# A change to a kernel

A Trainium2 kernel in raw Bass. Each change is traced through the code before it is run; then its result is given, and at the end why.

## The inputs

The reference program's inputs, by name, type and shape:

~~~text
L0_attn_hidden: float32 [4, 1024, 256]
L0_attn_Wq: float32 [256, 256]
L0_attn_Wk: float32 [256, 256]
L0_attn_Wv: float32 [256, 256]
L0_attn_Wo: float32 [256, 256]
L0_ffn_gate_w: float32 [8, 256]
L0_ffn_lb_bias: float32 [8]
L0_ffn_expert_gate_w: float32 [8, 128, 256]
L0_ffn_expert_up_w: float32 [8, 128, 256]
L0_ffn_expert_down_w: float32 [8, 256, 128]
L0_ffn_shared_gate_w: float32 [256, 256]
L0_ffn_shared_up_w: float32 [256, 256]
L0_ffn_shared_down_w: float32 [256, 256]
~~~

## The kernel

This version passes the check below. Parts that the changes do not touch are left out, as marked.

~~~python
from contextlib import ExitStack
import concourse.bass as bass
from concourse import mybir
F32 = mybir.dt.float32
F32R = mybir.dt.float32r
I32 = mybir.dt.int32
BF16 = mybir.dt.bfloat16
ALU = mybir.AluOpType
ACT = mybir.ActivationFunctionType
AX = mybir.AxisListType
P = 128
D = 256
# ... lines 13 to 20 left out
E = 8
# ... lines 22 to 35 left out
def layer(nc, x, wqkvo, wgate, bias, wffn, identity, consts, out):
    T = x.shape[0]
    NT = T // P
    NG = T // GT
    GPB = 1024 // GT
    XC = 8
    NS = wffn.shape[1] - E
# ... lines 43 to 45 left out
    EW = 4
    at, NCONST = constants(T)
    with ExitStack() as ctx:
        def sb(name, shape, dt=F32):
            return ctx.enter_context(nc.sbuf_tensor(name, shape, dt))
        def sem(name):
            return ctx.enter_context(nc.semaphore(name))
# ... lines 53 to 84 left out
        onesf = sb("onesf", [P, P])
# ... lines 86 to 88 left out
        wfraw = sb("wfraw", [P, NS + EW, 6 * P])
        cst = sb("cst", [P, NCONST])
        before = sb("before", [P, P], BF16)
# ... lines 92 to 104 left out
        counts = sb("counts", [P, 4, E])
        tile_e, tile_w = sb("tile_e", [P, NTS]), sb("tile_w", [P, NTS])
        tile_ei, tile_row = sb("tile_ei", [P, NTS + 2], I32), sb("tile_row", [P, NTS], I32)
        zin = sb("zin", [P, 4, ZR])
        h1 = sb("h1", [P, 2, 2, P])
        dest_f, dest = sb("dest_f", [P, 4]), sb("dest", [P, 4], I32)
        bdflat = bd[:, :, :, :].rearrange("p a b c -> p (a b c)")
        wF = [bdflat[:, h * 8192:h * 8192 + (E + NS) * 6 * P].rearrange("p (e c) -> p e c", e=E + NS) for h in range(2)]
        wAflat = wA[:, :, :, :, :].rearrange("p a w k c -> p (a w k c)")
        raw_of = [wfraw[:, NS + e, :] for e in range(EW)] + [
            f(wAflat[:, c:c + 6 * P]) for c in (0, 6 * P, 2048, 2048 + 6 * P)]
        z1 = wAflat[:, 0:2 * 2 * D].rearrange("p (b a c) -> p b a c", b=2, a=2)
        hT = wAflat[:, 2048:2048 + 2 * 2 * P].rearrange("p (b a c) -> p b a c", b=2, a=2)
        ps = ctx.enter_context(nc.psum_tensor("ps", [P, 8, 512], F32))
        S = [ps[:, 2 * i:2 * i + 2, :] for i in range(2)]
        yo = wfraw[:, :, :].rearrange("p e c -> p (e c)")[:, 0:4 * D].rearrange("p (b c) -> p b c", b=4)
        hf = o[:, 0, :, :].rearrange("p b c -> p (b c)").rearrange("p (e c) -> p e c", e=2)
        sg = y
        hh = [bdflat[:, 8192 * e + 7680:8192 * (e + 1)].rearrange("p (a c) -> p a c", a=2) for e in range(NS)]
        ya = [v[:, :, :, :, :].rearrange("p a t h c -> p (a t h c)")[:, 0:K * TPG * D].rearrange(
            "p (j t d) -> p j t d", j=K, t=TPG) for v in (vt, vm)]
        ya += [wfraw[:, :, :].rearrange("p e c -> p (e c)")[:, c:c + K * TPG * D].rearrange(
            "p (j t d) -> p j t d", j=K, t=TPG) for c in (4 * D, 4 * D + K * TPG * D)]
        table = [probs[:, i, 0:NTS * E].rearrange("p (t e) -> p t e", e=E) for i in range(2)]
        esc = probs[:, 0, 640:640 + NT * E].rearrange("p (t e) -> p t e", e=E)
        token_sum = probs[:, 0, 896:896 + NT]
        wsum = probs[:, 1, 640:640 + E]
        few = probs[:, 1, 704:704 + E * NT].rearrange("p (e k) -> p e k", e=E)
        def const(name):
            return cst[:, at[name][0]:at[name][0] + at[name][1]]
        kTflat = kT[:, :, :, :, :, :].rearrange("p a b k c q -> p (a b k c q)")
        s_zt = [sem(f"zT_loaded_{i}") for i in range(5)]
        zt_places = [qy[:, 0], qy[:, 1]] + [flat[:, c:c + 2 * KT * GT].rearrange("p (a k c) -> p a k c", a=2, k=KT)
                                            for flat, c in ((kTflat, 0), (kTflat, 1024), (wAflat, 3072))]
        zt_order = [g % 2 for g in range(GA)] + [(g - GA) % 5 for g in range(GA, NG)]
        zt_of = [(zt_places[n], s_zt[n], 16 * (zt_order[:g].count(n) + 1)) for g, n in enumerate(zt_order)]
        PV, RT, BANK_A, BANK_B = 4, 5, 6, 7
        pv = ps[:, PV, 0:HPT * 2 * VC].rearrange("p (a b) -> p a b", a=HPT)
        s_x = [sem(f"x_loaded_{i}") for i in range(XC)]
        s_w2 = sem("weights_vo_loaded")
# ... lines 145 to 150 stand in the diff
        s_v1 = sem("ones_beside_v")
        s_wA = sem("attention_weights_split")
        s_wAl = sem("attention_weights_lo")
        s_bd0 = sem("bd_zeroed")
        s_bn = [sem(f"bn_stats_{i}_ready") for i in range(2)]
        s_st = [sem(f"mean_var_{i}_ready") for i in range(2)]
        s_ve = [sem(f"var_eps_{i}_ready") for i in range(2)]
        s_rs = [sem(f"rstd_{i}_ready") for i in range(2)]
        s_yz = [sem("y_ready"), sem("z_ready")]
        s_yTp, s_yTh, s_yTl = sem("yT_in_psum"), sem("yT_hi"), sem("yT_lo")
        s_qp, s_qh, s_ql = sem("q_in_psum"), sem("q_hi"), sem("q_lo")
        s_kp, s_kh, s_kl = sem("k_in_psum"), sem("k_hi"), sem("k_lo")
        s_vp, s_v = sem("v_in_psum"), sem("v_copied")
        s_halo = sem("key_halo_copied")
        s_bd = [sem("bd_loaded_0"), sem("bd_loaded_1")]
        s_S, s_R, s_RT = sem("scores_in_psum"), sem("block_maxima"), sem("maxima_transposed")
        s_nm, s_nh, s_nl = sem("neg_max"), sem("neg_max_hi"), sem("neg_max_lo")
        s_mr = [sem("mrow_loaded_0"), sem("mrow_loaded_1")]
        s_M, s_P = sem("scores_shifted"), sem("probs_ready")
        s_pv, s_rd, s_o = sem("pv_in_psum"), sem("denominators"), sem("o_ready")
        s_oTp, s_oTh, s_oTl = sem("oT_in_psum"), sem("oT_hi"), sem("oT_lo")
        s_wo, s_x2 = sem("attention_out_in_psum"), sem("x2_ready")
        s_zTp, s_zTh, s_zTl = sem("zT_in_psum"), sem("zT_hi"), sem("zT_lo")
        s_lgp, s_lg = sem("logits_in_psum"), sem("logits_ready")
        s_zst = sem("zT_stored")
        s_tok = sem("tokens_numbered")
        s_rk, s_cum, s_sl, s_ix, s_sc = (sem("ranking_step"), sem("places_in_psum"), sem("slot_step"),
                                         sem("slots_ready"), sem("rows_scattered"))
        s_cnt, s_fo, s_fill, s_tab, s_tw = (sem("counts_in_psum"), sem("fill_places"), sem("tiles_filled"),
                                            sem("tile_table"), sem("tile_weights"))
        s_zin, s_ysc = [sem(f"rows_loaded_{i}") for i in range(4)], [sem(f"rows_out_{i}") for i in range(4)]
        s_T, s_zh, s_zl = sem("rows_transposed"), sem("rows_hi"), sem("rows_lo")
        s_g1, s_s1, s_h1 = sem("tile_gate_up"), sem("tile_silu"), sem("tile_hidden")
        s_hT, s_hTh, s_hTl = sem("hidden_transposed"), sem("hiddenT_hi"), sem("hiddenT_lo")
        s_d1, s_y1, s_ds, s_df = sem("tile_out"), sem("tile_scaled"), sem("tile_places"), sem("tile_places_float")
        s_ya = [sem(f"expert_rows_{i}") for i in range(4)]
        s_yy, s_cb = sem("expert_rows_together"), sem("expert_rows_added")
        s_wG = sem("router_weights_split")
        s_esc = sem("router_scores")
        s_rt, s_cs, s_tot = sem("routing_step"), sem("column_sums"), sem("totals_in_psum")
# ... lines 191 to 195 left out
        w_copy = nc.dram_tensor("w_copy", (P, E - EW, 6 * P), F32, kind="Internal").ap()
# ... lines 197 to 199 left out
        def wait_apart(eng, s, value):
            if not isinstance(value, int):
                value = eng.to_reg(value)
                eng.wait_ge(s_w, 16)
            eng.wait_ge(s, value)
        def after(eng, s, value):
            if not isinstance(value, int) or value > 0:
                eng.wait_ge(s, value)
        def sweep(eng, step, prologue, epilogue):
            prologue()
            for g in range(4):
                step(g, g // 2, g % 2, min(g, 3), 2)
            with eng.Fori(2, NG // 2 - 1) as i:
                step(2 * i, i, 0, 3, 2)
                step(2 * i + 1, i, 1, 3, 2)
            step(NG - 2, NG // 2 - 1, 0, 3, 1)
            step(NG - 1, NG // 2 - 1, 1, 3, 0)
            epilogue()
        def sweep_tiles(eng, tile, begin=None):
            def eight(q, first, last):
                if begin:
                    begin(q)
                for m in range(8):
                    tile(q, m, first, last)
            eight(0, True, False)
            with eng.Fori(1, NTS // 8 - 1) as q:
                eight(q, False, False)
            eight(NTS // 8 - 1, False, True)
        def later(q, m, d):
            return 8 * q + m + d, 2 * q + (m + d) // 4, (m + d) % 4
        XPC = NT // XC
        with nc.Block() as block:
            @block.sync
            def _(eng):
                xv = x.rearrange("(t p) d -> p t d", p=P)
                eng.dma_start(xs[:, 0:XPC, :], xv[:, 0:XPC, :]).then_inc(s_x[0], 16)
                eng.dma_start(identf[:, :], identity).then_inc(s_id, 16)
                eng.dma_start(wraw[:, 0:1024], wqkvo[:, 0:1024]).then_inc(s_w, 16)
                eng.dma_start(wraw[:, 1024:2048], wqkvo[:, 1024:2048]).then_inc(s_w2, 16)
                eng.dma_start(graw[:, :, :], wgate).then_inc(s_const, 16)
                eng.dma_start(biasb[:, :], bias.partition_broadcast(P)).then_inc(s_const, 16)
                eng.dma_start(cst[:, :], consts).then_inc(s_const, 16)
# ... lines 242 to 256 stand in the diff
                        eng.dma_start(
                            f(bd[HD * h:HD * h + HD, par, :, WIN * h:WIN * h + WIN]),
                            f(qT[HD * h:HD * h + HD, :, :, :]).rearrange("p a k (b c) -> p (a k b) c", c=WIN)
                        ).then_inc(s_bd[par], 16)
                def load_mrow(b, pb):
                    eng.wait_ge(s_nl, b + 1)
                    eng.dma_start(f(mrow[:, pb, :]).rearrange("h (a c) -> h a c", c=32),
                                  f(negs[:, pb, :])).then_inc(s_mr[pb], 16)
                def store_zt(G):
                    eng.wait_ge(s_zTl, G + 1)
                    eng.wait_ge(s_zTh, G + 1)
                    dst = zT_dram[G] if isinstance(G, int) else zT_dram[bass.ds(G, 1), :, :].rearrange("o p c -> p (o c)")
                    eng.dma_start(dst, f(zT[:, :, :, :]).rearrange("p a k c -> p (a k c)")).then_inc(s_zst, 16)
                def step(g, half, par, old, ahead):
# ... lines 271 to 282 stand in the diff
                            eng.wait_ge(s_ql, g + 2)
                            eng.wait_ge(s_qh, g + 2)
                            load_bd(g + 1, 1 - par, range(0, 5))
                        if n == 1 and ahead:
                            load_bd(g + 1, 1 - par, range(5, 8))
                        if n == 2 and old >= 2:
                            store_zt(g - 2)
                def prologue():
                    eng.wait_ge(s_bd0, 2)
                    eng.wait_ge(s_ql, 1)
                    eng.wait_ge(s_qh, 1)
                    load_bd(0, 0, range(8))
                    load_mrow(0, 0)
                def epilogue():
                    eng.wait_ge(s_S, BPG * NG)
                    eng.wait_ge(s_zst, 32)
                    for g in range(2):
                        eng.dma_start(f(qy[:, g, :, :, :]).rearrange("p a k c -> p (a k c)"), zT_dram[g]).then_inc(s_zt[g], 16)
                    store_zt(NG - 2)
                    store_zt(NG - 1)
                    eng.wait_ge(s_zst, 16 * NG)
                sweep(eng, step, prologue, epilogue)
                eng.wait_ge(s_setup, 1)
                eng.wait_ge(s_fo, 1)
                for e in range(E):
                    row = eng.value_load(fill_at[0:1, e:e + 1], min_val=0, max_val=E * REGION - P)
                    eng.dma_start(z_slots[bass.ds(row, P), :], fill[:, :]).then_inc(s_fill, 16)
                eng.dma_start(z_slots[E * REGION:E * REGION + P, :], fill[:, :]).then_inc(s_fill, 16)
                eng.wait_ge(s_fill, 16 * (E + 1))
                eng.wait_ge(s_sc, 64 * NG)
                eng.wait_ge(s_tab, 1)
                row_regs = [eng.alloc_register(f"row_{m}") for m in range(8)]
                def rows_of(q):
                    eng.load(row_regs, tile_row[0:1, bass.ds(8 * q, 8)])
                def load_rows(q8, m8, first, last):
                    t, q, m = later(q8, m8, 0)
                    row = eng.snap(row_regs[m8], min_val=0, max_val=E * REGION)
                    read = (t - 3, 2 * (t - 3)) if isinstance(t, int) else (eng.to_reg(t - 3), eng.to_reg(2 * (t - 3)))
                    after(eng, s_T, read[0])
                    after(eng, s_df, read[1])
                    eng.dma_start(zin[:, m, :], z_slots[bass.ds(row, P), :]).then_inc(s_zin[m], 16)
# ... lines 324 to 345 left out
            def _(eng):
# ... lines 347 to 365 left out
                chain(eng.memset(onesf[:, :], 1.0))
# ... lines 367 to 378 left out
                chain(eng.tensor_copy(before[:, :], const("before")))
# ... lines 380 to 403 left out
                def expert_lo(e):
                    eng.wait_ge(s_wFh, e + 1)
                    eng.tensor_tensor(wF[1][:, e, :], raw_of[e], f(wF[0][:, e, :]), ALU.subtract).then_inc(s_wFl, 1)
# ... lines 407 to 435 left out
            def _(eng):
# ... lines 437 to 441 left out
                def bank(n):
                    return ps[:, n, :].rearrange("p (a c) -> p a c", a=2)
# ... lines 444 to 485 left out
                def maxima_T(b, n):
# ... lines 487 to 489 left out
                    eng.transpose(ps[0:32, RT, 0:P], rmax[:, (n or 0) % 2, :], identf[:, :]).then_inc(s_RT, 1)
# ... lines 491 to 506 left out
                def oT_of(G, par):
                    eng.wait_ge(s_o, 2 * BPG * (G + 1))
                    for n in range(BPG):
                        mm = eng.transpose(ps[:, BANK_B, n * P:(n + 1) * P], o[:, par, n, :], identf[:, :])
                    mm.then_inc(s_oTp, 1)
                def wo_of(G):
                    eng.wait_ge(s_oTl, G + 1)
                    for t in range(TPG):
                        for c in range(2):
                            mm = product(bank(BANK_B)[:, t, :], lambda a: oT[:, a, c, 2 * t:2 * t + 2, :].rearrange("p b q -> p (b q)"),
                                         lambda b: wA[:, b, 3, c, :], c == 0, c == 1)
                    mm.then_inc(s_wo, 1)
                def zT_of(G, par):
                    eng.wait_ge(s_x2, TPG * (G + 1))
                    eng.wait_ge(s_yz[1], TPG * (G + 1))
                    transposes(z[:, par], BANK_B, s_zTp)
                def logits_of(G):
                    eng.wait_ge(s_zTl, G + 1)
                    for t in range(TPG):
                        for k in range(KT):
                            for a in range(2):
                                mm = eng.matmul(ps[:, BANK_B, 16 * t:16 * t + 16], zT[:, a, k, t * P:(t + 1) * P],
# ... lines 529 to 531 left out
                def places_of(G):
                    eng.wait_ge(s_rk, 10 * G + 8)
                    one = [sel[:, bass.ds(TPG * G + t, 1), :].rearrange("p o e -> p (o e)") for t in range(TPG)]
                    out = [ps[:, RT, 256 + E * t:256 + E * (t + 1)] for t in range(TPG)]
# ... lines 536 to 591 left out
                def prologue():
# ... lines 593 to 596 left out
                    k_of(0, BANK_B)
# ... lines 598 to 615 left out
                                         lambda b: zt_of[g][0][:, b, k, :], k == 0, k == KT - 1)
                    mm.then_inc(s_gu, 1)
                def down(i):
                    e = i % NS
                    eng.wait_ge(s_hl, i + 1)
                    after(eng, s_acc, i - 1)
                    for t in range(TPG):
                        mm = product(bank(2 + e)[:, t, :], lambda a: hh[e][:, a, t * P:(t + 1) * P],
                                     lambda b: wF[b][:, E + e, 4 * P:6 * P], True, True)
                    mm.then_inc(s_yd, 1)
                def epilogue():
                    eng.wait_ge(s_nm, BPG * NG)
                    places_of(NG - 3)
                    pv_of(BPG * NG - 1, 1, BPG - 1, True)
                    eng.wait_ge(s_wSl, 1)
                    gate_up(0)
                    eng.wait_ge(s_zTl, NG - 1)
                    oT_of(NG - 1, 1)
                    gate_up(1)
                    wo_of(NG - 1)
                    down(0)
                    eng.wait_ge(s_x2, TPG * NG)
                    logits_of(NG - 2)
                    gate_up(2)
                    eng.wait_ge(s_lg, NG - 1)
                    zT_of(NG - 1, 1)
                    eng.wait_ge(s_ix, NG - 2)
                    places_of(NG - 2)
                    down(1)
                    gate_up(3)
                    logits_of(NG - 1)
                    down(2)
                    gate_up(4)
                    eng.wait_ge(s_ix, NG - 1)
                    places_of(NG - 1)
                    down(3)
                    gate_up(5)
                    eng.wait_ge(s_ix, NG)
                    eng.matmul(ps[:, RT, 288:288 + E], onesb[:, :], seen[:, :], start=True, stop=True).then_inc(s_cnt, 1)
                sweep(eng, step, prologue, epilogue)
# ... lines 656 to 664 stand in the diff
                def weights(e, a, c0, c1):
                    return wF[a][:, bass.ds(e, 1), c0:c1].rearrange("p o c -> p (o c)")
                def rows_T(t, q, m):
                    eng.wait_ge(s_zin[m], 16 * (q + 1))
                    after(eng, s_zl, t - 1)
                    for k in range(KT):
                        mm = eng.transpose(ps[:, 4 + m % 2, k * P:(k + 1) * P], zin[:, m, k * P:(k + 1) * P], identf[:, :])
                    mm.then_inc(s_T, 1)
                def tile_gate_up(t, q, m, reg):
                    e = eng.snap(expert_regs[reg], min_val=0, max_val=E - 1)
                    eng.wait_ge(s_zl, t + 1)
                    after(eng, s_h1, t - 1)
                    for k in range(KT):
                        mm = product(ps[:, m % 2, 0:2 * P], lambda a: z1[:, m % 2, a, k * P:(k + 1) * P],
                                     lambda b: weights(e, b, 2 * k * P, 2 * (k + 1) * P), k == 0, k == KT - 1)
# ... lines 680 to 685 stand in the diff
                    e = eng.snap(expert_regs[reg], min_val=0, max_val=E - 1)
                    eng.wait_ge(s_hTl, t + 1)
                    if isinstance(t, int) and t < 2:
                        eng.wait_ge(s_acc, NS * GA - 1 + t)
                    after(eng, s_y1, t - 1)
                    product(ps[:, 2 + m % 2, 0:D], lambda a: hT[:, m % 2, a, :],
                            lambda b: weights(e, b, 4 * P, 6 * P), True, True).then_inc(s_d1, 1)
                def tile(q, m, first, last):
                    if not (last and m >= 6):
                        rows_T(*later(q, m, 2))
                    if not (last and m == 7):
                        tile_gate_up(*later(q, m, 1), m + 2)
# ... lines 698 to 704 stand in the diff
                eng.wait_ge(s_wFl, E)
                experts_of(0)
                tile_gate_up(0, 0, 0, 1)
                down(NS * GA - 1)
                eng.wait_ge(s_hf, NS * GA)
                sweep_tiles(eng, tile, experts_of)
                eng.wait_ge(s_h1, NTS)
                gate_up(NS * GA)
                tile_down(NTS - 1, NTS // 4 - 1, 3, 8)
                eng.wait_ge(s_y1, NTS)
                for i in range(NS * GA, NS * NG):
                    if i + 1 < NS * NG:
                        gate_up(i + 1)
                    down(i)
            @block.scalar
            def _(eng):
                def flat(ap):
                    return ap.rearrange("p a k c -> p (a k c)")
                def hi_of(dst, src_bank, s_in, s_out, G):
                    eng.wait_ge(s_in, G + 1)
                    eng.copy(dst, ps[:, src_bank, :].rearrange("p (a c) -> p a c", a=2)).then_inc(s_out, 1)
                def v_copy(G, par):
                    if isinstance(G, int) and G == 0:
                        eng.wait_ge(s_v1, 3)
                    eng.wait_ge(s_vp, G + 1)
                    src = ps[:, BANK_A, :].rearrange("p (t h d) -> p t h d", t=TPG, h=H)
                    eng.copy(vt[:, par, :, :, 0:HD].rearrange("p t h d -> p (t h) d"),
                             src.rearrange("p t h d -> p (t h) d"))
                    eng.copy(vm[64:P, par, :, :, 0:HD].rearrange("p t h d -> p (t h) d"),
                             src[0:64].rearrange("p t h d -> p (t h) d"))
                    eng.copy(vm[0:64, par, 1, :, 0:HD], src[64:P, 0])
                    eng.copy(vm[0:64, 1 - par, 0, :, 0:HD], src[64:P, 1]).then_inc(s_v, 1)
                def k_hi(G, par, at=BANK_A):
                    hi_of(kT[:, par, 0, :, 1:BPG + 1, :].rearrange("p k b c -> p k (b c)"), at, s_kp, s_kh, G)
                def exp_of(b, n, first):
                    eng.wait_ge(s_M, b + 1)
                    if not (first and n < 2):
                        eng.wait_ge(s_pv, b - 1)
                    eng.activation(probs[:, n % 2, :], S[n % 2].rearrange("p a c -> p (a c)"), ACT.Exp,
                                   scale=HD ** -0.5).then_inc(s_P, 1)
                def oT_hi(G):
                    eng.wait_ge(s_oTp, G + 1)
                    eng.copy(oT[:, 0, :, :, :].rearrange("p c b q -> p b c q"),
                             ps[:, BANK_B, :].rearrange("p (b c q) -> p b c q", b=BPG, c=2)).then_inc(s_oTh, 1)
                def zT_hi(G, stored):
                    if stored:
                        eng.wait_ge(s_zst, 16 * G)
                    hi_of(zT[:, 0, :, :], BANK_B, s_zTp, s_zTh, G)
                def step(g, half, par, old, ahead):
                    for n in range(BPG):
                        if old == 0 and n == 0:
                            eng.wait_ge(s_wAl, 2)
                        if n == BPG - 1 and ahead == 0:
                            eng.wait_ge(s_wf, 16 * (1 + EW))
                            eng.wait_ge(s_S, BPG * NG)
                            eng.copy(wF[0][:, E:E + NS, :], wfraw[:, 0:NS, :]).then_inc(s_wSh, 1)
                        exp_of(BPG * g + n, n, old == 0)
                        if n == 0 and ahead:
                            hi_of(qT[:, 0, :, :], BANK_A, s_qp, s_qh, g + 1)
                        if n == 0 and old:
                            oT_hi(g - 1)
                        if n == 1 and ahead:
                            eng.wait_ge(s_kl, g + 1)
                            eng.copy(kT[:, 1 - par, :, :, 0, :].rearrange("p a k c -> p (a k) c"),
                                     f(kT[:, par, :, :, BPG, :]).rearrange("p a k c -> p (a k) c")).then_inc(s_halo, 1)
                            k_hi(g + 1, 1 - par)
                        if n == 2 and ahead:
                            v_copy(g + 1, 1 - par)
                        if n == 3 and ahead == 2:
                            hi_of(yT[:, 0, :, :], BANK_A, s_yTp, s_yTh, g + 2)
                        if n == 3 and old:
                            zT_hi(g - 1, old >= 2)
                def prologue():
                    for h in range(2):
                        eng.wait_ge((s_w, s_w2)[h], 16)
                        eng.copy(wA[:, 0, 2 * h:2 * h + 2, :, :].rearrange("p w k c -> p (w k c)"),
                                 wraw[:, h * 1024:(h + 1) * 1024]).then_inc(s_wA, 1)
                        if h == 0:
                            hi_of(yT[:, 0, :, :], BANK_A, s_yTp, s_yTh, 0)
                    hi_of(qT[:, 0, :, :], BANK_A, s_qp, s_qh, 0)
                    k_hi(0, 0, BANK_B)
                    v_copy(0, 0)
                    hi_of(yT[:, 0, :, :], BANK_A, s_yTp, s_yTh, 1)
                def silu_of(i):
                    eng.wait_ge(s_gu, i + 1)
                    after(eng, s_hf, i - 1)
                    eng.activation(sg[:, i % NS, :], ps[:, i % NS, 0:GT], ACT.Silu).then_inc(s_sg, 1)
                def hidden_hi_of(i):
                    eng.wait_ge(s_hf, i + 1)
                    after(eng, s_yd, i - 1)
                    eng.copy(hh[i % NS][:, 0, :], hf[:, i % NS, :]).then_inc(s_hh, 1)
                    g = i // NS
                    if i % NS == NS - 1:
                        later_groups = [n for n in range(g + 1, NG) if zt_order[n] == zt_order[g]][:1]
                        for n in later_groups:
                            eng.dma_start(f(zt_of[n][0]), zT_dram[n].rearrange("p (a k c) -> p a k c", a=2, k=KT)
# ... lines 801 to 807 stand in the diff
                    expert_hi(0)
                    oT_hi(NG - 1)
                    hidden_hi_of(0)
                    expert_hi(1)
                    silu_of(1)
                    hidden_hi_of(1)
                    expert_hi(2)
                    silu_of(2)
                    expert_hi(3)
                    zT_hi(NG - 1, True)
                    hidden_hi_of(2)
                    expert_hi(4)
                sweep(eng, step, prologue, epilogue)
                def rows_hi(t, q, m):
                    eng.wait_ge(s_T, t + 1)
                    after(eng, s_g1, t - 1)
                    eng.copy(z1[:, m % 2, 0, :], ps[:, 4 + m % 2, 0:D]).then_inc(s_zh, 1)
                for i in range(3, NS * GA):
                    silu_of(i)
                    if i == NS * GA - 1:
                        eng.wait_ge(s_wFl, E)
                        rows_hi(0, 0, 0)
                        rows_hi(1, 0, 1)
                    hidden_hi_of(i)
                    if i < E - 2:
                        expert_hi(i + 2)
                    if i == 4:
                        eng.wait_ge(s_rk, 10 * NG)
                        eng.activation(esc, logits[:, :, :], ACT.Sigmoid).then_inc(s_esc, 1)
                for n in range(2, 5):
                    g = GA + n
                    eng.dma_start(f(zt_of[g][0]), zT_dram[g].rearrange("p (a k c) -> p a k c", a=2, k=KT)
                                  ).then_inc(zt_of[g][1], 16)
                def silu(t, q, m):
                    eng.wait_ge(s_g1, t + 1)
                    after(eng, s_h1, t - 1)
                    eng.activation(h1[:, m % 2, 0, :], ps[:, m % 2, 0:P], ACT.Silu).then_inc(s_s1, 1)
                def hidden_hi(t, q, m):
                    eng.wait_ge(s_hT, t + 1)
                    after(eng, s_d1, t - 1)
                    eng.copy(hT[:, m % 2, 0, :], ps[:, 6 + m % 2, 0:P]).then_inc(s_hTh, 1)
                def scaled(t, q, m):
                    eng.wait_ge(s_d1, t + 1)
                    after(eng, s_ysc[m], 16 * q)
                    w = tile_w[:, t:t + 1] if isinstance(t, int) else tile_w[:, bass.ds(t, 1)]
                    eng.activation(yo[:, m, :], ps[:, 2 + m % 2, 0:D], ACT.Copy, scale=w).then_inc(s_y1, 1)
# ... lines 854 to 862 left out
                eng.wait_ge(s_tw, 1)
# ... lines 864 to 869 left out
            def _(eng):
                def lo_of(dst, hi, src_bank, s_in, s_out, G):
                    eng.wait_ge(s_in, G + 1)
                    eng.tensor_tensor(dst, ps[:, src_bank, :].rearrange("p (a c) -> p a c", a=2), f(hi),
# ... lines 874 to 877 left out
                def oT_lo(G):
                    eng.wait_ge(s_oTh, G + 1)
                    eng.tensor_tensor(oT[:, 1, :, :, :].rearrange("p c b q -> p b c q"),
                                      ps[:, BANK_B, :].rearrange("p (b c q) -> p b c q", b=BPG, c=2),
# ... lines 882 to 890 left out
                def normalise(which, G, par=0, sent=False):
# ... lines 892 to 894 left out
                    for t in range(TPG):
                        eng.tensor_scalar((y, z[:, par])[which][:, t, 0:D],
                                          xs[:, bass.ds(TPG * G + t, 1), :].rearrange("p o d -> p (o d)"),
                                          mv[:, which, t, 0:1], rstd[:, which, t:t + 1], ALU.subtract, ALU.mult
# ... lines 899 to 905 left out
                def neg_max(b, n):
                    eng.wait_ge(s_RT, b + 1)
                    eng.tensor_reduce(negm[:, n % 2, :], ps[0:32, RT, 0:P].rearrange("p (g q) -> p q g", g=4), AX.X,
# ... lines 909 to 914 left out
                def o_of(b, par, n):
# ... lines 916 to 919 left out
                    for c in range(2):
                        sl = slice(64 * c, 64 * c + 64)
                        eng.wait_ge(s_rd, 2 * b + c + 1)
                        eng.tensor_tensor(o[sl, par, n, :].rearrange("p (a d) -> p a d", d=HD),
                                          pv[sl, :, VC * c:VC * c + HD],
                                          rden[sl, :].unsqueeze(2).to_broadcast([64, HPT, HD]),
                                          ALU.mult).then_inc(s_o, 1)
                def residual(G):
                    eng.wait_ge(s_wo, G + 1)
                    for t in range(TPG):
                        xt = xs[:, bass.ds(TPG * G + t, 1), :].rearrange("p o d -> p (o d)")
                        eng.tensor_tensor(xt, xt, ps[:, BANK_B, t * D:(t + 1) * D], ALU.add).then_inc(s_x2, 1)
                    wait_apart(eng, s_x2, TPG * (G + 1))
                def logits_add(G):
                    eng.wait_ge(s_lgp, G + 1)
                    eng.tensor_reduce(logits[:, bass.ds(TPG * G, TPG), :],
                                      ps[:, BANK_B, 0:32].rearrange("p (t a e) -> p t e a", t=2, a=2), AX.X,
                                      ALU.add).then_inc(s_lg, 1)
                def link(ins, value):
                    ins.then_inc(s_rk, 1)
                    eng.wait_ge(s_rk, value)
                def comparisons(G):
# ... lines 942 to 946 left out
                    link(eng.tensor_tensor(lg, lg, biasb[:, :].unsqueeze(1).to_broadcast([P, TPG, E]), ALU.add), 10 * G + 1)
                    eng.tensor_tensor(cmp_gt[:, :, :, :], other, own, ALU.is_gt).then_inc(s_rk, 1)
                    link(eng.tensor_tensor(cmp_eq[:, :, :, :], other, own, ALU.is_equal), 10 * G + 3)
                    link(eng.tensor_tensor(cmp_eq[:, :, :, :], cmp_eq[:, :, :, :], lower, ALU.mult), 10 * G + 4)
                def ranks(G):
                    link(eng.tensor_tensor(cmp_gt[:, :, :, :], cmp_gt[:, :, :, :], cmp_eq[:, :, :, :], ALU.add), 10 * G + 5)
                    link(eng.tensor_reduce(rank[:, :, :], cmp_gt[:, :, :, :], AX.X, ALU.add), 10 * G + 6)
# ... lines 954 to 958 left out
                def first_expert(G, par):
                    eng.wait_ge(s_rk, 10 * G + 8)
                    link(eng.tensor_tensor(cmp_gt[:, :, 0, :], chosen[:, 0, :, :],
                                           const("expert").unsqueeze(1).to_broadcast([P, TPG, E]), ALU.mult), 10 * G + 9)
                    link(eng.tensor_reduce(z[:, par, :, D + 1], cmp_gt[:, :, 0, :], AX.X, ALU.add), 10 * G + 10)
# ... lines 964 to 967 left out
                def places(G, par):
                    eng.wait_ge(s_cum, G + 1)
                    eng.tensor_tensor(slots[:, :, :], ps[:, RT, 256:256 + TPG * E].rearrange("p (t e) -> p t e", e=E),
# ... lines 971 to 974 left out
                    eng.tensor_tensor(slot_of[:, :, :, :], slots[:, :, :].unsqueeze(1).to_broadcast([P, K, TPG, E]),
                                      chosen[:, :, :, :], ALU.mult).then_inc(s_sl, 1)
# ... lines 977 to 982 left out
                def step(g, half, par, old, ahead):
                    for n in range(BPG):
# ... lines 985 to 1010 left out
                        if n == 0:
                            if ahead:
                                lo_of(qT[:, 1, :, :], qT[:, 0, :, :], BANK_A, s_qh, s_ql, g + 1)
                            if ahead == 2:
                                for c in (1,) if old == 0 else range(2, XC) if old == 2 else ():
# ... lines 1016 to 1029 left out
                        if n == 3:
                            if ahead == 2:
                                lo_of(yT[:, 1, :, :], yT[:, 0, :, :], BANK_A, s_yTh, s_yTl, g + 2)
                            if old:
                                lo_of(zT[:, 1, :, :], zT[:, 0, :, :], BANK_B, s_zTh, s_zTl, g - 1)
                def prologue():
# ... lines 1036 to 1053 left out
                    k_lo(0, 0, BANK_B)
# ... lines 1055 to 1063 left out
                def hidden_of(i):
# ... lines 1065 to 1067 left out
                    eng.tensor_tensor(hf[:, e, :], sg[:, e, :], ps[:, e, GT:2 * GT], ALU.mult).then_inc(s_hf, 1)
                def accumulate(i):
# ... lines 1070 to 1073 left out
                    eng.tensor_tensor(xg, xg, ps[:, 2 + e, :], ALU.add).then_inc(s_acc, 1)
# ... lines 1075 to 1078 left out
                def epilogue():
# ... lines 1080 to 1086 left out
                    statistics(1, NG - 1)
                    accumulate(0)
                    logits_add(NG - 2)
                    hidden_lo_of(1)
                    hidden_of(2)
                    normalise(1, NG - 1, 1, True)
                    routing(NG - 2, 0)
                    lo_of(zT[:, 1, :, :], zT[:, 0, :, :], BANK_B, s_zTh, s_zTl, NG - 1)
                    places(NG - 2, 0)
                    accumulate(1)
                    hidden_lo_of(2)
                    hidden_of(3)
                    logits_add(NG - 1)
                    routing(NG - 1, 1)
                    accumulate(2)
                    hidden_lo_of(3)
                    hidden_of(4)
                    places(NG - 1, 1)
                sweep(eng, step, prologue, epilogue)
                count = [0]
                def link(ins):
                    count[0] += 1
                    ins.then_inc(s_rt, 1)
                    eng.wait_ge(s_rt, count[0])
                tokens, tiles, tiles_end, mean_w = (counts[:, i, :] for i in range(4))
                def over_tiles(ap):
                    return ap.unsqueeze(1).to_broadcast([P, NTS, E])
                def count_tiles():
                    eng.wait_ge(s_cnt, 1)
                    eng.wait_ge(s_pv, BPG * NG)
                    link(eng.tensor_copy(tokens, ps[:, RT, 288:288 + E]))
                    eng.tensor_tensor(fill_at[:, :], tokens, const("region"), ALU.add).then_inc(s_fo, 1)
                    link(eng.tensor_tensor(few, tokens.unsqueeze(2).to_broadcast([P, E, NT]),
                                           const("tile_rows").unsqueeze(1).to_broadcast([P, E, NT]), ALU.is_gt))
                    link(eng.tensor_reduce(tiles, few, AX.X, ALU.add))
                    link(eng.tensor_tensor(few[:, :, 0:E], tiles.unsqueeze(1).to_broadcast([P, E, E]),
                                           const("upto").rearrange("p (e f) -> p e f", e=E), ALU.mult))
                    link(eng.tensor_reduce(tiles_end, few[:, :, 0:E], AX.X, ALU.add))
                def tile_table():
                    link(eng.tensor_tensor(table[0], const("tile").unsqueeze(2).to_broadcast([P, NTS, E]),
                                           over_tiles(tiles_end), ALU.is_ge))
# ... lines 1128 to 1133 stand in the diff
                    link(eng.tensor_tensor(tile_w[:, :], tile_w[:, :], table[0][:, :, 0], ALU.add))
                    link(eng.memset(tile_ei[:, :], 0))
                    link(eng.tensor_scalar(tile_ei[:, 1:NTS + 1], tile_e[:, :], 1.0 * (E - 1), None, ALU.min))
                    link(eng.tensor_scalar(tile_row[:, :], tile_w[:, :], 1.0 * E * REGION, None, ALU.min))
                    eng.memset(h1[:, 0, 0, 0:1], 0.0).then_inc(s_tab, 1)
                def token_weights():
                    eng.wait_ge(s_esc, 1)
                    link(eng.tensor_tensor(esc, esc, sel[:, :, :], ALU.mult))
                    link(eng.tensor_reduce(token_sum, esc, AX.X, ALU.add))
                def weight_sums():
                    link(eng.tensor_scalar(token_sum, token_sum, 1e-8, None, ALU.add))
                    link(eng.reciprocal(token_sum, token_sum))
                    link(eng.tensor_tensor(esc, esc, token_sum.unsqueeze(2).to_broadcast([P, NT, E]), ALU.mult))
                    eng.tensor_reduce(wsum, esc.rearrange("p t e -> p e t"), AX.X, ALU.add).then_inc(s_cs, 1)
                def mean_weights():
# ... lines 1149 to 1161 stand in the diff
                                      ALU.subtract).then_inc(s_zl, 1)
                def destinations(t, q, m):
                    eng.wait_ge(s_zin[m], 16 * (q + 1))
                    ef = tile_e[:, t:t + 1] if isinstance(t, int) else tile_e[:, bass.ds(t, 1)]
                    eng.tensor_scalar(dest_f[:, m:m + 1], zin[:, m, D + 1:D + 2], ef, 1.0 * T,
                                      ALU.not_equal, ALU.mult).then_inc(s_df, 1)
                    eng.wait_ge(s_df, 2 * t + 1)
                    eng.tensor_tensor(dest_f[:, m:m + 1], dest_f[:, m:m + 1], zin[:, m, D:D + 1], ALU.add).then_inc(s_df, 1)
                for i in range(4, NS * GA):
                    if i > 4:
                        hidden_of(i)
                    if i == NS * GA - 1:
                        for t in range(2):
                            rows_lo(t, 0, t)
                            destinations(t, 0, t)
                        hidden_lo_of(i)
                    accumulate(i - 1)
                    if i < NS * GA - 1:
                        hidden_lo_of(i)
                    if i in between:
                        between[i]()
                def hidden(t, q, m):
                    eng.wait_ge(s_s1, t + 1)
                    after(eng, s_hT, t - 1)
                    eng.tensor_tensor(h1[:, m % 2, 1, :], h1[:, m % 2, 0, :], ps[:, m % 2, P:2 * P], ALU.mult).then_inc(s_h1, 1)
                def hidden_lo(t, q, m):
                    eng.wait_ge(s_hTh, t + 1)
                    eng.tensor_tensor(hT[:, m % 2, 1, :], ps[:, 6 + m % 2, 0:P], f(hT[:, m % 2, 0, :]),
                                      ALU.subtract).then_inc(s_hTl, 1)
                def destinations_int(t, q, m):
                    eng.wait_ge(s_df, 2 * t + 2)
                    after(eng, s_ysc[m], 16 * q)
                    eng.tensor_copy(dest[:, m:m + 1], dest_f[:, m:m + 1]).then_inc(s_ds, 1)
                def tile(q, m, first, last):
                    if not (last and m >= 6):
                        rows_lo(*later(q, m, 2))
                        destinations(*later(q, m, 2))
                    if not (last and m == 7):
                        hidden(*later(q, m, 1))
                    hidden_lo(*later(q, m, 0))
# ... lines 1202 to 1221 left out
def kernel(**inputs):
# ... lines 1223 to 1256 left out
    arrays = {
# ... lines 1258 to 1261 left out
        "wffn": np.stack(ffn, 1),
# ... lines 1263 to 1272 left out
~~~

## The check

Each version is built for the chip and then run in the instruction-level simulator with its race detector on. The run must end, and the outputs must be finite and agree with the reference within bounds. A version can fail by a data race, a semaphore race, a deadlock, NaN or inf, wrong values, a read of memory that it has not written, or a refusal by the build. The simulator fills memory that was never written with NaN and refuses most reads of bytes that still belong to an earlier tile. The race detector takes semaphore waits and drains, with what follows from them, as order. Queue order serves between TensorE's matmuls and transposes, except in the row-tile case below; on another engine it does not order a compute instruction's write after an earlier compute instruction's read, whatever the distance. It also counts as data races, when nothing orders them, two engines on one PSUM bank and 32-partition quadrant, reads included; two matmuls from different row tiles of one tiling mode into one bank and quadrant; and two Pool instructions in which different Q7 cores both read or both write the same 16 partitions, the cores being counted from each operand's start partition. A wait on an engine's compute instruction covers its earlier compute instructions. Most reads of SBUF or PSUM bytes last written under another tensor's name are refused, padding included.

## Change 1, to the kernel above

~~~diff
--- before.py
+++ after.py
@@ -145,6 +145,7 @@
         s_w = sem("weights_loaded")
         s_id, s_const = sem("identity_loaded"), sem("constants_loaded")
         s_wcp = sem("weights_copied")
+        s_wf2 = sem("last_experts_weights_loaded")
         s_wf = sem("ffn_weights_loaded")
         s_pool = sem("pool_setup")
         s_setup = sem("constants_ready")
@@ -242,15 +243,17 @@
                 def load_x(i):
                     eng.dma_start(xs[:, i * XPC:(i + 1) * XPC, :],
                                   xv[:, i * XPC:(i + 1) * XPC, :]).then_inc(s_x[i], 16)
-                load_x(1)
+                for i in range(1, 5):
+                    load_x(i)
                 def load_in_step(g, n):
-                    if g < 2 and 4 * g + n + 2 < XC:
-                        load_x(4 * g + n + 2)
-                    if g == 1 and n == 2:
+                    if g < 2 and n >= 2 and 3 + 2 * g + n < XC:
+                        load_x(3 + 2 * g + n)
+                    if (g, n) == (1, 3):
                         eng.dma_start(wfraw[:, 0:NS, :], wffn[:, E:E + NS, :]).then_inc(s_wf, 16)
-                    if g == 2:
-                        eng.dma_start(w_copy[:, n, :], wffn[:, EW + n, :]).then_inc(s_wcp, 16)
-                    if g == 3:
+                    if g in (2, 3) and n >= 2:
+                        c = 2 * (g - 2) + n - 2
+                        eng.dma_start(w_copy[:, c, :], wffn[:, EW + c, :]).then_inc(s_wcp, 16)
+                    if g == NG - 2:
                         eng.dma_start(wfraw[:, NS + n, :], wffn[:, n, :]).then_inc(s_wf, 16)
                 def load_bd(g, par, heads):
                     for h in heads:
@@ -271,12 +274,12 @@
                     for n in range(BPG):
                         if ahead or n < BPG - 1:
                             load_mrow(BPG * g + n + 1, (n + 1) % 2)
-                        if isinstance(g, int) and g < 4:
+                        if isinstance(g, int):
                             load_in_step(g, n)
                         if ahead == 0:
                             eng.wait_ge(s_vp, NG)
                             eng.wait_ge(s_wcp, 16 * (E - EW))
-                            eng.dma_start(raw_of[EW + n], w_copy[:, n, :]).then_inc(s_wf, 16)
+                            eng.dma_start(raw_of[EW + n], w_copy[:, n, :]).then_inc(s_wf2, 16)
                         if n == 0 and ahead:
                             if old == 0:
                                 eng.wait_ge(s_bd0, 3)
@@ -656,9 +659,9 @@
                 for i in range(4, NS * GA - 2):
                     down(i)
                     gate_up(i + 2)
-                    if i == 8:
+                    if i == 9:
                         eng.wait_ge(s_cs, 1)
-                        eng.matmul(ps[:, PV, 0:E], onesf[:, :], wsum, start=True, stop=True).then_inc(s_tot, 1)
+                        eng.matmul(ps[:, BANK_B, 0:E], onesf[:, :], wsum, start=True, stop=True).then_inc(s_tot, 1)
                 expert_regs = [eng.alloc_register(f"expert_{m}") for m in range(10)]
                 def experts_of(q):
                     eng.load(expert_regs, tile_ei[0:1, bass.ds(8 * q, 10)])
@@ -680,6 +683,8 @@
                     mm.then_inc(s_g1, 1)
                 def hidden_T(t, q, m):
                     eng.wait_ge(s_h1, t + 1)
+                    if isinstance(t, int) and t == 1:
+                        eng.wait_ge(s_tw, 1)
                     after(eng, s_hTl, t - 1)
                     eng.transpose(ps[:, 6 + m % 2, 0:P], h1[:, m % 2, 1, :], identf[:, :]).then_inc(s_hT, 1)
                 def tile_down(t, q, m, reg):
@@ -698,7 +703,6 @@
                     hidden_T(*later(q, m, 0))
                     if not (first and m == 0):
                         tile_down(*later(q, m, -1), m)
-                eng.wait_ge(s_tw, 1)
                 rows_T(0, 0, 0)
                 rows_T(1, 0, 1)
                 down(NS * GA - 2)
@@ -801,7 +805,7 @@
                                           ).then_inc(zt_of[n][1], 16)
                 def expert_hi(e):
                     if e == EW:
-                        eng.wait_ge(s_wf, 16 * (1 + E))
+                        eng.wait_ge(s_wf2, 16 * (E - EW))
                     eng.copy(wF[0][:, e, :], raw_of[e]).then_inc(s_wFh, 1)
                 def epilogue():
                     silu_of(0)
@@ -1128,6 +1132,7 @@
                     link(eng.tensor_reduce(tile_e[:, :], table[0], AX.X, ALU.add))
                     link(eng.tensor_tensor(table[0], table[0], over_tiles(tiles), ALU.mult))
                     link(eng.tensor_reduce(tile_w[:, :], table[0], AX.X, ALU.add))
+                def tile_places():
                     link(eng.tensor_tensor(tile_w[:, :], const("tile"), tile_w[:, :], ALU.subtract))
                     link(eng.tensor_scalar(table[0][:, :, 0], tile_e[:, :], 1.0 * REGION, None, ALU.mult))
                     link(eng.tensor_scalar(tile_w[:, :], tile_w[:, :], 1.0 * P, None, ALU.mult))
@@ -1149,13 +1154,14 @@
                     eng.wait_ge(s_tot, 1)
                     link(eng.tensor_scalar(mean_w, tokens, 1.0, None, ALU.max))
                     link(eng.reciprocal(mean_w, mean_w))
-                    link(eng.tensor_tensor(mean_w, mean_w, ps[:, PV, 0:E], ALU.mult))
+                    link(eng.tensor_tensor(mean_w, mean_w, ps[:, BANK_B, 0:E], ALU.mult))
                 def tile_weights():
                     link(eng.tensor_tensor(table[1], tile_e[:, :].unsqueeze(2).to_broadcast([P, NTS, E]),
                                            over_tiles(const("expert")), ALU.is_equal))
                     link(eng.tensor_tensor(table[1], table[1], over_tiles(mean_w), ALU.mult))
                     eng.tensor_reduce(tile_w[:, :], table[1], AX.X, ALU.add).then_inc(s_tw, 1)
-                between = {4: count_tiles, 5: tile_table, 6: token_weights, 7: weight_sums, 8: mean_weights, 9: tile_weights}
+                between = {4: count_tiles, 5: tile_table, 6: tile_places, 7: token_weights, 8: weight_sums, 9: mean_weights,
+                           10: tile_weights}
                 def rows_lo(t, q, m):
                     eng.wait_ge(s_zh, t + 1)
                     eng.tensor_tensor(z1[:, m % 2, 1, :], ps[:, 4 + m % 2, 0:D], f(z1[:, m % 2, 0, :]),
~~~

### Trace

1. The diff, hunk by hunk.
 - A new semaphore, `s_wf2`.
 - Sync: `load_x(1..4)` moves up front. Chunks 5 to 7, the `wfraw[:, 0:NS]` load, the `w_copy` writes (`s_wcp`) and the `wfraw[:, NS + n]` loads (`s_wf`) move to other steps.
 - `step` calls `load_in_step` for every integer `g`, and the `raw_of[EW + n]` loads now increment `s_wf2`.
 - Tensor: the total matmul moves from `i == 8`, bank `PV` (4), to `i == 9`, bank `BANK_B` (7).
 - Tensor: `hidden_T` waits on `s_tw` at `t == 1`, and the `s_tw` wait before `rows_T(0, 0, 0)` goes.
 - Scalar: `expert_hi(EW)` waits on `s_wf2`.
 - Vector: `tile_table` is split, with `tile_places` as its second half. `mean_weights` reads `BANK_B`, and `between` shifts by one from entry 6.

2. Is every x chunk loaded once? Before the steps: 0, then 1 to 4. At g=0, n=2 and 3 give 5 and 6. At g=1, n=2 gives 7, and n=3 gives 8, which `< XC` excludes. All eight are covered, each on its own `s_x[i]`. The vector block has a loop over `c` for chunks `(1,)` at old 0 and `range(2, XC)` at old 2; its body is left out. Chunk 7 is issued at sync step g=1, n=2, behind `load_mrow` of block 7, which needs only `s_nl` from group 1. A vector wait at g=2 therefore does not block its own producer.

3. Do the weight copies stay complete? For g=2, n=2,3: c=0,1. For g=3, n=2,3: c=2,3. Four increments make 64, which equals `16 * (E - EW)` with E=8 and EW=4. The last step waits for the full 64 before reading `w_copy`, so every row is in DRAM first.

4. Does `load_in_step` run at `NG - 2`? `sweep` passes Python integers for 0 to 3, NG-2 and NG-1, and loop values otherwise. With `isinstance(g, int)` the comparison `g == NG - 2` is met once, and n=0..3 fills `wfraw[:, NS..NS+3]`. `s_wf` gets 16 at (1, 3) and 64 here, 80 in all. Scalar waits `16 * (1 + EW)` = 80 at step NG-1, n=3, before copying `wfraw[:, 0:NS]`, and `expert_hi(0..3)` come later on that queue.
 The 80 is now every increment of the semaphore. The Trainium skill's DMA page warns that an intermediate value does not tell which bytes have landed; the full count leaves no such case. The new `s_wf2` gets 4 × 16 = 64, and `expert_hi(4)` waits 64, also the full count. `expert_lo(e)` waits on `s_wFh`, so it inherits both. Any other use of `s_wf` would lie in left-out lines; no printed line waits for more than 80.

5. Does `wfraw` have another tenant when the loads come later? `yo` and `ya[2:]` alias it, but `yo` is written in `scaled`, in the tile phase. Loading at NG-2 rather than step 3 overlaps no printed reader or writer.

6. Are i=9 on the tensor engine and i=10 on the vector engine reached? `wF` holds E+NS rows of 768 columns below column 7680 of each half, so NS ≤ 2; `hf` has e=2, so NS=2. The passing kernel reaches i=8 in `range(4, NS * GA - 2)`, or its vector wait on `s_tot` would never end. So NS·GA ≥ 11, and being even ≥ 12. Then 9 lies in `range(4, 10)` and 10 in `range(4, 12)`. Both run at the smallest case.

7. Is there a wait cycle around `s_cs` and `s_tot`? Vector i=8 ends in `weight_sums`, which increments `s_cs`. Vector i=9 runs `hidden_of(9)`, `accumulate(8)`, `hidden_lo_of(9)`, then `mean_weights` waits on `s_tot`. Tensor i=9 runs `down(9)`, needing `s_hl` 10 (from `hidden_lo_of(9)`) and `s_acc` 8 (`accumulate(7)`); then `gate_up(11)`, whose head is left out but which reuses the bank that `hidden_of(9)` frees; then the matmul. All vector producers precede the `s_tot` wait. `token_weights` at i=7 needs `s_esc`, issued by scalar at its i=4 once routing ends. No cycle appears.

8. Is bank 7 free for the matmul at i=9? Its last printed users are the NG-1 transposes, `zT_hi`, `lo_of`, `logits_of(NG - 1)` and `logits_add(NG - 1)`. The vector ones precede `weight_sums`, so `s_cs` covers them. `lo_of` itself waited on `s_zTh`, so the scalar read is covered too. The shared experts use banks 0 to 3. The matmul has `start=True`, so old written bits there do not matter, and no group is open in bank 7.

9. Who overwrites bank 7 next, and does `mean_weights` read first? `hidden_T` writes `6 + m % 2`: t=0 goes to bank 6, t=1 to bank 7. In `tile(0, 1)`, `later(0, 1, 0)` gives the integer t=1, so the added `s_tw` wait applies. `s_tw` comes from `tile_weights` at i=10, after the bank read at i=9, and a wait covers the earlier vector instructions. Later odd tiles follow on the same queue. The read cannot meet this write.

10. What did the removed wait protect?
 - Bank 4: `rows_T(0)` formerly had to follow the `PV` read of `mean_weights`; that read is gone. Attention's `pv` reads in `o_of` precede `weight_sums`, which the tensor engine awaited at i=9.
 - Bank 5: `rows_T(1)` writes the bank that holds the counts that `count_tiles` reads at vector i=4, again before `s_cs`.
 - `tile_ei`: `experts_of(0)` loads it. Its writes are now in `tile_places` at i=6, still before `weight_sums` at i=8, and each is linked.
 - Bank 0: `tile_gate_up(0)` waits on `s_zl` 1, produced at the vector's last trip after `hidden_of(10)`.
 - `tile_w`: scalar's own `wait_ge(s_tw, 1)` stays, though the lines next to it are partly left out.

11. Does the split alter data? `tile_w` and `table[0]` from i=5 are linked and next used at i=6; `accumulate` and `hidden_of` between them touch neither. `tile_row` is computed at i=6, before `tile_weights` overwrites `tile_w` at i=10. `link` counts `s_rt` in emission order, so the shift leaves its values consistent. `s_tab` fires at i=6; sync then loads rows, needed by `rows_T` after tensor i=9, and nothing at i ≤ 6 printed depends on those rows.

12. Weighing. Both `s_wf` waits see full counts, the moved loads cover every index, and no wait cycle was found. The riskiest new access is the vector read of bank 7 in `mean_weights` against `hidden_T`, closed by `eng.wait_ge(s_tw, 1)` at t == 1; next is the early `rows_T`, closed by the `s_cs` wait at i=9. Unseen lines leave a small remainder. The forecast is that the version passes.

Verdict before the run: it passes the check (chance of passing: 90 in 100).

### Result

The version passed the check.

## Why change 1 passed

A near version failed with a semaphore race:

~~~text
SemaphoreRace: Activation (I-5513) waits for semaphore $118 ffn_weights_loaded >= 80, which can be met by SP (I-276) (incremented it to 80) and also by SP (I-286) (incremented it to 112): on hardware the wait may pass after either.
~~~

From that version to this one:

~~~diff
--- before.py
+++ after.py
@@ -146,4 +146,5 @@
         s_id, s_const = sem("identity_loaded"), sem("constants_loaded")
         s_wcp = sem("weights_copied")
+        s_wf2 = sem("last_experts_weights_loaded")
         s_wf = sem("ffn_weights_loaded")
         s_pool = sem("pool_setup")
@@ -279,5 +280,5 @@
                             eng.wait_ge(s_vp, NG)
                             eng.wait_ge(s_wcp, 16 * (E - EW))
-                            eng.dma_start(raw_of[EW + n], w_copy[:, n, :]).then_inc(s_wf, 16)
+                            eng.dma_start(raw_of[EW + n], w_copy[:, n, :]).then_inc(s_wf2, 16)
                         if n == 0 and ahead:
                             if old == 0:
@@ -805,5 +806,5 @@
                 def expert_hi(e):
                     if e == EW:
-                        eng.wait_ge(s_wf, 16 * (1 + E))
+                        eng.wait_ge(s_wf2, 16 * (E - EW))
                     eng.copy(wF[0][:, e, :], raw_of[e]).then_inc(s_wFh, 1)
                 def epilogue():
~~~

The change moves the four `wfraw[:, NS + n, :]` loads to `g == NG - 2`. The `raw_of[EW + n]` loads follow in the last step, so the two sets can be in flight together. On `s_wf` the `wfraw[:, 0:NS, :]` load adds 16 and the four others 64. Scalar waits for at least 80, `16 * (1 + EW)`, before `eng.copy(wF[0][:, E:E + NS, :], wfraw[:, 0:NS, :])`.

In the near version the last four loads also incremented `s_wf`, up to 144. Its message says that the wait for 80 can be met by I-276 (to 80) and also by I-286 (to 112). These are likely the last `NG - 2` load and the second `raw_of` load. The rule comes from that message. The Trainium skill's DMA page agrees: with two DMAs in flight on one semaphore, early completions of the later fill the count before the earlier has landed.

Here `.then_inc(s_wf2, 16)` takes the last four, so 80 and `16 * (E - EW)` = 64 are each a semaphore's full printed total.

The kernel before the change also shared `s_wf`, but it issued the `wfraw[:, NS + n, :]` loads at `g == 3`, long before the last step. Which wait ordered them there is not traced here. A chip run is not run.

The trace in hindsight. Step 4 decided it: it counted 16 + 64 = 80 on `s_wf` and 64 on `s_wf2`, and cited the warning about intermediate values, which is the near version's fault. Step 10's `hidden_of(10)` supposes the smallest case, NS·GA = 12, which the printed lines give only as a lower bound. Steps 2, 7 and 10 lean on left-out lines: the chunk loop's body, the head of `gate_up` and the neighbours of scalar's `s_tw` wait. Step 12 ranked the bank 7 read first, while the near run shows that without the semaphore split a break did occur. The pass settles, for the simulator, the doubts about bank 7, the removed `s_tw` wait and the shifted `between` entries.

To carry over. When DMA loads are moved next to later loads on the same semaphore, check that each wait asks for the total of all increments that can be in flight by then, that each increment it does not count is ordered after the wait or after the increments it counts, or that the later loads have a semaphore of their own.
